# A change to a kernel

A Trainium2 kernel in raw Bass for eight cores. Each change is traced through the code before it is run; then its result is given, and at the end why.

## The inputs

From the reference program:

~~~python
kernel_name = 'mk_macaron_d1_jaxref_1024_1c3033'
def setup_inputs(seed: int = 0):
    np.random.seed(seed)
    _w = jnp.asarray
    def _L0_attn_setup():
        import jax, jax.numpy as jnp
        import numpy as np
        D_MODEL = 1024
        N_HEADS = 16
        D_HEAD = D_MODEL // N_HEADS
        SEQ = 4096
        BATCH = 1
        key = jax.random.key(seed)
        kx, kq, kk, kv, ko = jax.random.split(key, 5)
        scale = (1.0 / D_MODEL) ** 0.5
        return {'x': jax.random.normal(kx, (BATCH, SEQ, D_MODEL), dtype=jnp.float32), 'W_Q': jax.random.normal(kq, (D_MODEL, D_MODEL), dtype=jnp.float32) * scale, 'W_K': jax.random.normal(kk, (D_MODEL, D_MODEL), dtype=jnp.float32) * scale, 'W_V': jax.random.normal(kv, (D_MODEL, D_MODEL), dtype=jnp.float32) * scale, 'W_o': jax.random.normal(ko, (D_MODEL, D_MODEL), dtype=jnp.float32) * scale}
    _L0_attn_in = _L0_attn_setup()
    def _L0_ffn_setup():
        import jax, jax.numpy as jnp
        import numpy as np
        B, S, D, E = (4, 4096, 1024, 8)
        key = jax.random.key(seed)
        k1, k2, k3, k4, k5 = jax.random.split(key, 5)
        scale = 1.0 / np.sqrt(D)
        return {'x': jax.random.normal(k1, (B, S, D), dtype=jnp.float32), 'Wg': jax.random.normal(k2, (D, D), dtype=jnp.float32) * scale, 'bg': jnp.zeros((D,), dtype=jnp.float32), 'We': jax.random.normal(k3, (E, D, D), dtype=jnp.float32) * scale, 'be': jnp.zeros((E, D), dtype=jnp.float32)}
    _L0_ffn_in = _L0_ffn_setup()
    _d = {
        "L0_attn_x": _L0_attn_in["x"],
        "L0_attn_W_Q": _L0_attn_in["W_Q"],
        "L0_attn_W_K": _L0_attn_in["W_K"],
        "L0_attn_W_V": _L0_attn_in["W_V"],
        "L0_attn_W_o": _L0_attn_in["W_o"],
        "L0_ffn_Wg": _L0_ffn_in["Wg"],
        "L0_ffn_bg": _L0_ffn_in["bg"],
        "L0_ffn_We": _L0_ffn_in["We"],
        "L0_ffn_be": _L0_ffn_in["be"],
    }
    _x0 = _d["L0_attn_x"]
    _d["L0_attn_x"] = jax.random.normal(jax.random.fold_in(jax.random.key(seed), 1), (4, 4096, 1024), dtype=_x0.dtype)
    del _x0
    return _d
~~~

## The kernel

This version passes the check below. Parts that the changes do not touch are left out, as marked.

~~~python
import contextlib
import numpy as np
import concourse.bass as bass
import concourse.mybir as mybir
from concourse.bass_utils import run_bass_kernel_spmd
from concourse.bass_core_rust import IndirectOffsetOnAxis
F32 = mybir.dt.float32
BF16 = mybir.dt.bfloat16
F16 = mybir.dt.float16
U32 = mybir.dt.uint32
AX = mybir.AxisListType.X
AF = mybir.ActivationFunctionType
ALU = mybir.AluOpType
B, S, D, H, DH, E = 4, 4096, 1024, 16, 64, 8
NT = S // 128
NOWN = NT // 2
EXP_SHIFT = 20.0
LN_EPS = 1e-5
NEG_BIG = -1e30
SKIP = 65536
X_SCALE = 1024.0
W_TOP = 16384.0
def build_masks(role):
    k = np.arange(128)[:, None]
    q = np.arange(128)[None, :]
    tri = np.where(k > q, NEG_BIG, 0.0)
    blk = np.full((128, 128), NEG_BIG if role == 0 else 0.0)
    return np.ascontiguousarray(np.concatenate([tri, blk], axis=1).astype(np.float32))
class Program:
    def __init__(self, nc):
        self.nc = nc
        self.parts = []
        self.sems = []
        self.end = nc.alloc_semaphore("phase_end")
        self.clear = nc.alloc_semaphore("phase_clear")
    def sem(self, name):
        s = self.nc.alloc_semaphore(name)
        self.sems.append(s)
        return s
    def phase(self, sp, pe, act, dve, pool):
        self.parts.append((sp, pe, act, dve, pool, self.sems))
        for s in self.sems:
            self.nc.release_semaphore(s)
        self.sems = []
    def run(self, e, which):
        for i, part in enumerate(self.parts):
            part[which](e)
            e.drain().then_inc(self.end, 1)
            e.wait_ge(self.end, 5 * (i + 1))
            if which == 4:
                for s in part[5]:
                    e.sem_clear(s)
                e.drain().then_inc(self.clear, 1)
            e.wait_ge(self.clear, i + 1)
def build_program():
    nc = bass.Bass("TRN2", target_bir_lowering=False)
    def din(name, shape):
        return nc.dram_tensor(name, shape, F32, kind="ExternalInput").ap()
    def scratch(name, shape, dt=F32):
        return nc.dram_tensor(name, shape, dt, kind="Internal").ap()
# ... lines 61 to 70 left out
    out_d = nc.dram_tensor("out_d", [NOWN * 128, D], F32, kind="ExternalOutput").ap()
# ... lines 72 to 80 left out
    def const(name, a):
        return nc.inline_tensor(np.ascontiguousarray(a, dtype=np.float32), name=name).ap()
# ... lines 83 to 92 left out
    A = nc.alloc_sbuf_tensor
# ... lines 94 to 109 left out
    PS = [nc.alloc_psum_tensor(f"ps{i}", [128, 1024], F32) for i in range(4)]
# ... lines 111 to 113 left out
    def sem(name):
        return prog.sem(name)
    def sems(name, n):
        return [prog.sem(f"{name}{i}") for i in range(n)]
    def pool_sems(name, n):
        return [nc.alloc_semaphore(f"{name}{i}") for i in range(n)]
# ... lines 120 to 124 left out
        def sp(e):
            for sb, src in consts:
                e.dma_start(out=sb[:], in_=src).then_inc(s_cst, 16)
        def dve(e):
            e.wait_ge(s_cst, 16 * len(consts))
            e.tensor_copy(out=idb[:], in_=id32[:])
            e.tensor_copy(out=maskb[:], in_=maskf[:])
            e.memset(quarter[:, 0:32], 1.0)
            e.memset(quarter[:, 32:128], 0.0)
        def none(e):
            pass
        prog.phase(sp, none, none, dve, none)
    def phase_ffn(tag, src_d, dst_d, ntiles, split):
# ... lines 138 to 140 left out
        def T(name, shape, dt=F32):
            return fs.enter_context(nc.sbuf_tensor(tag + name, shape, dt))
# ... lines 143 to 156 left out
        exps = T("exps", [128, D], BF16)
        bns = [T(f"bns{i}", [128, 12]) for i in range(2)]
        mv = T("mv", [128, ntiles * 2])
        lnvar = T("lnvar", [128, ntiles])
        sume = T("sume", [128, ntiles])
        rec = T("rec", [128, ntiles])
        mx8 = [T(f"mx8{i}", [128, 8]) for i in range(2)]
        nmx = [T(f"nmx{i}", [128, 1]) for i in range(2)]
        mi8 = [T(f"mi8{i}", [128, 8], U32) for i in range(2)]
        eu = [T(f"eu{i}", [128, 1], U32) for i in range(2)]
        ef = [T(f"ef{i}", [128, 1]) for i in range(2)]
        oh = T("oh", [128, ntiles * 8])
        cnt = T("cnt", [128, (ntiles + 1) * 8])
        val = T("val", [128, ntiles * 4])
        cmp_e = T("cmpe", [128, 8 * ntiles])
        tl = T("tl", [128, 8])
        end = T("end", [128, 8])
        base = T("base", [128, 8])
        place = T("place", [128, ntiles * 8])
        slot = T("slot", [128, ntiles])
        ge = T("ge", [128, ntiles * (nb + 1)])
        toh = T("toh", [128, ntiles * nb])
        sdiv = T("sdiv", [128, ntiles])
        pmod = T("pmod", [128, ntiles])
        cmp_b = T("cmpb", [128, nb * 8])
        eb = T("eb", [128, nb])
        same = T("same", [128, nb])
        bsel = T("bsel", [128, nb])
        wsel = T("wsel", [128, nb])
        bidx = T("bidx", [128, nb], U32)
        widx = [T(f"widx{g}", [128, nb], U32) for g in range(4)]
        poh = [T(f"poh{i}", [128, 128]) for i in range(2)]
        tval = [T(f"tval{i}", [128, nb * 4]) for i in range(2)]
        gidx = T("gidx", [128, nb], U32)
        gfl = T("gfl", [128, nb])
        empty = T("empty", [128, nb])
        sfl = T("sfl", [128, nb])
        sidx = T("sidx", [128, nb], U32)
        stat = T("stat", [128, nb * 4])
        xg = [T(f"xg{i}", [128, D]) for i in range(4)]
        xe = [T(f"xe{i}", [128, D]) for i in range(2)]
        eh = [T(f"eh{i}", [128, D], BF16) for i in range(2)]
        el = [T(f"el{i}", [128, D], BF16) for i in range(2)]
        ho = [T(f"ho{i}", [128, D]) for i in range(2)]
        fs.close()
        def v3(t, b):
            return t[:].rearrange("p (a b) -> p a b", b=b)
        wst = [we[:, i * 4096:(i + 1) * 4096].bitcast(F32) for i in range(2)]
        wpt = [we[:, (2 + i) * 4096:(3 + i) * 4096] for i in range(2)]
        mv3, oh3, cnt3, val3 = v3(mv, 2), v3(oh, 8), v3(cnt, 8), v3(val, 4)
        toh3, ge3, stat3 = v3(toh, nb), v3(ge, nb + 1), v3(stat, 4)
        def g(name):
            return sem(tag + "_" + name)
        s_wg = sems(tag + "_wg", 4)
        s_x = sems(tag + "_x", 3)
        s_bn, s_ag, s_lv, s_rs, s_xn = g("bn"), g("ag"), g("lv"), g("rs"), g("xn")
        s_tp, s_xT, s_gm, s_lg, s_mx = g("tp"), g("xT"), g("gm"), g("lg"), g("mx")
        s_ng, s_mi, s_eu, s_ef, s_oh, s_c, s_se = [g(n) for n in ("ng", "mi", "eu", "ef", "oh", "c", "se")]
        s_rt, s_ro, s_wi, s_po, s_tv, s_om, s_gi = [g(n) for n in ("rt", "ro", "wi", "po", "tv", "om", "gi")]
        e_x, e_w = pool_sems(tag + "_ex", 4), pool_sems(tag + "_ew", 4)
        e_b, e_sc = pool_sems(tag + "_eb", 1)[0], pool_sems(tag + "_esc", 2)
        wg32 = we[:].bitcast(F32)
        s_xl, s_mr = g("xl"), g("mr")
        s_am, s_a1, s_at, s_tp1, s_tb, s_ws = [g(n) for n in ("am", "a1", "at", "tp1", "tb", "ws")]
        s_gh, s_gl, s_gs = g("gh"), g("gl"), g("gs")
        w_in = sems(tag + "_win", 2)
        w_hi, w_lo = g("whi"), g("wlo")
        w_out = pool_sems(tag + "_wout", 2) if split else None
        e_xl = g("exl")
        e_xn, e_tp, e_xT, e_mm, e_ad, e_rl, e_fi = [g("e" + n) for n in ("xn", "tp", "xT", "mm", "ad",
                                                                          "rl", "fi")]
        def sp(e):
            def x_load(t):
                if t >= 3:
                    e.wait_ge(s_xn, t - 2)
                e.dma_start(out=xt[t % 3][:], in_=src_d[t * 128:(t + 1) * 128, :]).then_inc(s_x[t % 3], 16)
            def w_load(j):
                if j >= 2:
                    e.wait_ge(w_lo, j - 1)
                e.dma_start(out=wst[j % 2], in_=we_rows[j * 128:(j + 1) * 128, :]).then_inc(w_in[j % 2], 16)
            x_load(0)
            for q in range(4):
                if split:
                    e.dma_start(out=wg32[:, q * 2048:(q + 1) * 2048].rearrange("p (c d) -> p c d", c=2),
                                in_=wg_in[q * 256:(q + 1) * 256, :].rearrange(
                                    "(c p) d -> p c d", p=128)).then_inc(s_wg[q], 16)
                else:
                    e.dma_start(out=wg[:, q * 4096:(q + 1) * 4096],
                                in_=wgp_d[:, q * 4096:(q + 1) * 4096]).then_inc(s_wg[q], 16)
            if split:
                x_load(1)
                x_load(2)
                e.wait_ge(s_gl, 4)
                e.dma_start(out=wgp_d, in_=wg[:]).then_inc(s_gs, 16)
            for t in range(1, ntiles):
                if t >= 3 or not split:
                    x_load(t)
                if split:
                    w_load(t - 1)
            if split:
                w_load(ntiles - 1)
                e.wait_ge(s_gs, 16)
        def pe(e):
            def gate_transposes(t):
                e.wait_ge(s_xn, t + 1)
                if t >= 2:
                    e.wait_ge(s_xl, t - 1)
                for c in range(8):
                    ins = e.transpose(out=PS[t % 2][:, c * 128:(c + 1) * 128],
                                      in_=xln[t % 2][:, c * 128:(c + 1) * 128], identity=id32[:])
                ins.then_inc(s_tp, 1)
            def gate_logits(t):
                e.wait_ge(s_xl, t + 1)
                if t >= 2:
                    e.wait_ge(s_lg, t - 1)
                for c in range(8):
                    if t == 0 and c % 2 == 0:
                        if split:
                            e.wait_ge(s_gl, c // 2 + 1)
                        else:
                            e.wait_ge(s_wg[c // 2], 16)
                    for n in range(2):
                        o = PS[2 + t % 2][:, n * 512:(n + 1) * 512]
                        h, l = xh[t % 2][:, c * 128:(c + 1) * 128], xl[t % 2][:, c * 128:(c + 1) * 128]
                        at = (c // 2) * 4096 + (c % 2) * 1024 + n * 512
                        wh, wl = wg[:, at:at + 512], wg[:, at + 2048:at + 2560]
                        e.matmul(o, h, wh, start=(c == 0), stop=False)
                        e.matmul(o, h, wl, start=False, stop=False)
                        ins = e.matmul(o, l, wh, start=False, stop=(c == 7))
                ins.then_inc(s_gm, 1)
            def greatest():
                e.wait_ge(s_a1, 1)
                e.transpose(out=PS[3][0:1, 0:128], in_=amax1[:], identity=id32[:]).then_inc(s_at, 1)
                e.wait_ge(s_tp1, 1)
                e.matmul(PS[3][:, 512:513], ones128[0:1, :], top1[:], start=True, stop=True).then_inc(s_tb, 1)
            def route():
                e.wait_ge(s_c, ntiles + 1)
                e.wait_ge(s_xl, ntiles)
                e.matmul(PS[0][:, 512:520], ones128[:], cnt3[:, ntiles, :], start=True, stop=True)
                e.matmul(PS[0][:, 0:ntiles * 8], before128[:], oh[:], start=True, stop=False)
                e.matmul(PS[0][:, 0:ntiles * 8], ones128[:], cnt[:, 0:ntiles * 8], start=False,
                         stop=True).then_inc(s_rt, 1)
                for t in range(ntiles):
                    e.wait_ge(s_po, t + 1)
                    e.wait_ge(s_tv, t + 1)
                    e.matmul(PS[1][:, 0:nb * 4], poh[t % 2][:], tval[t % 2][:], start=(t == 0),
                             stop=(t == ntiles - 1)).then_inc(s_om, 1)
            def tile_transposes(s):
                e.wait_ge(e_xn, s + 1)
                if s == 0:
                    e.wait_ge(s_ro, 1)
                if s == 1:
                    e.wait_ge(s_gi, 1)
                if s >= 2:
                    e.wait_ge(e_xl, s - 1)
                for c in range(8):
                    ins = e.transpose(out=PS[s % 2][:, c * 128:(c + 1) * 128],
                                      in_=xe[s % 2][:, c * 128:(c + 1) * 128], identity=id32[:])
                ins.then_inc(e_tp, 1)
            def tile_products(s):
                e.wait_ge(e_xl, s + 1)
                if s < 2:
                    e.wait_ge(s_lg, ntiles)
                else:
                    e.wait_ge(e_rl, s - 1)
                for q in range(4):
                    e.wait_ge(e_w[q], 16 * (s + 1))
                    for c in (2 * q, 2 * q + 1):
                        for n in range(2):
                            o = PS[2 + s % 2][:, n * 512:(n + 1) * 512]
                            xh = eh[s % 2][:, c * 128:(c + 1) * 128]
                            xl = el[s % 2][:, c * 128:(c + 1) * 128]
                            at = q * 4096 + (c % 2) * 1024 + n * 512
                            wh, wl = we[:, at:at + 512], we[:, at + 2048:at + 2560]
                            e.matmul(o, xh, wh, start=(c == 0), stop=False)
                            e.matmul(o, xh, wl, start=False, stop=False)
                            ins = e.matmul(o, xl, wh, start=False, stop=(c == 7))
                    ins.then_inc(e_mm, 1)
            gate_transposes(0)
            if split:
                greatest()
            for t in range(ntiles):
                if t + 1 < ntiles:
                    gate_transposes(t + 1)
                gate_logits(t)
            route()
            tile_transposes(0)
            for s in range(nb):
                if s + 1 < nb:
                    tile_transposes(s + 1)
                tile_products(s)
        def act(e):
            def deviation(t):
                e.wait_ge(s_ag, t + 1)
                e.activation(out=lnvar[:, t:t + 1], in_=mv[:, 2 * t + 1:2 * t + 2], func=AF.Ln,
                             bias=eps_ap).then_inc(s_lv, 1)
                e.wait_ge(s_lv, t + 1)
                e.activation(out=val3[:, t, 3:4], in_=lnvar[:, t:t + 1], func=AF.Exp,
                             scale=-0.5).then_inc(s_rs, 1)
                e.wait_ge(s_mr, t + 1)
                if t >= 2:
                    e.wait_ge(s_tp, t - 1)
                e.activation(out=xln[t % 2][:], in_=xt[t % 3][:], func=AF.Identity, bias=mrs[:, t:t + 1],
                             scale=val3[:, t, 3:4]).then_inc(s_xn, 1)
            def gate_copy(t):
                e.wait_ge(s_tp, t + 1)
                if t >= 2:
                    e.wait_ge(s_gm, t - 1)
                e.activation(out=xh[t % 2][:], in_=PS[t % 2][:], func=AF.Copy, scale=X_SCALE).then_inc(s_xT, 1)
            def gate_weight(q):
                e.wait_ge(s_ws, 1)
                e.activation(out=wg[:, q * 4096:q * 4096 + 2048], in_=wg32[:, q * 2048:(q + 1) * 2048],
                             func=AF.Copy, scale=wscale[:]).then_inc(s_gh, 1)
            def gate_exp(t):
                e.wait_ge(s_ng, t + 1)
                if t >= 1:
                    e.wait_ge(s_se, t)
                e.activation(out=exps[:], in_=lg[t % 2][:], func=AF.Exp, bias=nmx[t % 2][:],
                             accum_out=sume[:, t:t + 1]).then_inc(s_se, 1)
            def tile_copy(s):
                e.wait_ge(e_tp, s + 1)
                if s >= 2:
                    e.wait_ge(e_mm, 4 * (s - 1))
                e.activation(out=eh[s % 2][:], in_=PS[s % 2][:], func=AF.Copy).then_inc(e_xT, 1)
            def tile_relu(s):
                e.wait_ge(e_ad, s + 1)
                if s >= 2:
                    e.wait_ge(e_sc[s % 2], 16 * (s // 2))
                e.activation(out=ho[s % 2][:], in_=PS[2 + s % 2][:], func=AF.Relu,
                             scale=stat3[:, s, 1:2]).then_inc(e_rl, 1)
            def weight_high(j):
                e.wait_ge(w_in[j % 2], 16 * (j // 2 + 1))
                if j >= 2:
                    e.wait_ge(w_out[j % 2], 16 * (j // 2))
                e.activation(out=wpt[j % 2][:, 0:2048], in_=wst[j % 2], func=AF.Copy).then_inc(w_hi, 1)
            deviation(0)
            deviation(1)
            gate_copy(0)
            if split:
                for q in range(4):
                    gate_weight(q)
            for t in range(ntiles):
                if t + 2 < ntiles:
                    deviation(t + 2)
                if t + 1 < ntiles:
                    gate_copy(t + 1)
                if split:
                    weight_high(t)
                gate_exp(t)
            tile_copy(0)
            for s in range(nb):
                if s + 1 < nb:
                    tile_copy(s + 1)
                tile_relu(s)
        def dve(e):
            def gate_norm(t):
                b = t % 2
                e.wait_ge(s_x[t % 3], 16 * (t // 3 + 1))
                if t >= 2:
                    e.wait_ge(s_ag, t - 1)
                e.bn_stats(out=bns[b][:, 0:6], in_=xt[t % 3][:, 0:512])
                e.bn_stats(out=bns[b][:, 6:12], in_=xt[t % 3][:, 512:1024]).then_inc(s_bn, 1)
                e.wait_ge(s_bn, t + 1)
                e.bn_aggr(out=mv[:, 2 * t:2 * t + 2], in_=bns[b][:]).then_inc(s_ag, 1)
                e.wait_ge(s_rs, t + 1)
                e.scalar_tensor_tensor(out=mrs[:, t:t + 1], in0=mv[:, 2 * t:2 * t + 1], scalar=-1.0,
                                       in1=val3[:, t, 3:4], op0=ALU.mult, op1=ALU.mult).then_inc(s_mr, 1)
            def gate_low(t):
                b = t % 2
                e.wait_ge(s_xT, t + 1)
                if t >= 2:
                    e.wait_ge(s_gm, t - 1)
                e.scalar_tensor_tensor(out=xl[b][:], in0=PS[b][:], scalar=X_SCALE, in1=xh[b][:],
                                       op0=ALU.mult, op1=ALU.subtract).then_inc(s_xl, 1)
            def gate_weight():
                for q in range(4):
                    e.wait_ge(s_wg[q], 16)
                    e.tensor_reduce(out=amax[:, q:q + 1], in_=wg32[:, q * 2048:(q + 1) * 2048], axis=AX,
                                    op=ALU.max, apply_absolute_value=True).then_inc(s_am, 1)
                e.wait_ge(s_am, 4)
                e.tensor_reduce(out=amax1[:], in_=amax[:], axis=AX, op=ALU.max).then_inc(s_a1, 1)
                e.wait_ge(s_at, 1)
                e.tensor_reduce(out=top1[:], in_=PS[3][0:1, 0:128], axis=AX, op=ALU.max).then_inc(s_tp1, 1)
                e.wait_ge(s_tb, 1)
                e.tensor_scalar_max(out=topr[:], in0=PS[3][:, 512:513], scalar1=1e-30).then_inc(s_am, 1)
                e.wait_ge(s_am, 5)
                e.tensor_scalar_mul(out=wback[:], in0=topr[:], scalar1=1.0 / (W_TOP * X_SCALE))
                e.reciprocal(out=wscale[:], in_=topr[:]).then_inc(s_am, 1)
                e.wait_ge(s_am, 6)
                e.tensor_scalar_mul(out=wscale[:], in0=wscale[:], scalar1=W_TOP).then_inc(s_ws, 1)
                e.wait_ge(s_ws, 1)
                for q in range(4):
                    e.wait_ge(s_gh, q + 1)
                    e.scalar_tensor_tensor(out=wg[:, q * 4096 + 2048:(q + 1) * 4096],
                                           in0=wg32[:, q * 2048:(q + 1) * 2048], scalar=wscale[:],
                                           in1=wg[:, q * 4096:q * 4096 + 2048], op0=ALU.mult,
                                           op1=ALU.subtract).then_inc(s_gl, 1)
            def gate_choice(t):
                b = t % 2
                e.wait_ge(s_gm, t + 1)
                if t >= 2:
                    e.wait_ge(s_se, t - 1)
                    e.wait_ge(s_mi, t - 1)
                e.scalar_tensor_tensor(out=lg[b][:], in0=PS[2 + b][:], scalar=wback[:], in1=bg_sb[:],
                                       op0=ALU.mult, op1=ALU.add).then_inc(s_lg, 1)
                e.wait_ge(s_lg, t + 1)
                e.max(out=mx8[b][:], in_=lg[b][:]).then_inc(s_mx, 1)
                e.wait_ge(s_mx, t + 1)
                e.tensor_scalar_mul(out=nmx[b][:], in0=mx8[b][:, 0:1], scalar1=-1.0).then_inc(s_ng, 1)
                if t >= 2:
                    e.wait_ge(s_eu, t - 1)
                e.max_index(out=mi8[b][:], in_max=mx8[b][:], in_values=lg[b][:]).then_inc(s_mi, 1)
                e.wait_ge(s_mi, t + 1)
                if t >= 2:
                    e.wait_ge(s_ef, t - 1)
                e.tensor_single_scalar(out=eu[b][:], in_=mi8[b][:, 0:1], scalar=E - 1,
                                       op=ALU.bitwise_and).then_inc(s_eu, 1)
                e.wait_ge(s_eu, t + 1)
                if t >= 2:
                    e.wait_ge(s_oh, t - 1)
                e.tensor_copy(out=ef[b][:], in_=eu[b][:]).then_inc(s_ef, 1)
                e.wait_ge(s_ef, t + 1)
                e.tensor_single_scalar(out=oh3[:, t, :], in_=iota_s[:, 0:8], scalar=ef[b][:],
                                       op=ALU.is_equal).then_inc(s_oh, 1)
                e.wait_ge(s_oh, t + 1)
                e.wait_ge(s_c, t + 1)
                e.tensor_add(out=cnt3[:, t + 1, :], in0=cnt3[:, t, :], in1=oh3[:, t, :]).then_inc(s_c, 1)
            def route():
                e.wait_ge(s_se, ntiles)
                e.tensor_copy(out=val3[:, :, 0], in_=tokno[:, 0:ntiles])
                e.tensor_copy(out=val3[:, :, 2], in_=mv3[:, :, 0])
                e.reciprocal(out=rec[:], in_=sume[:]).then_inc(s_ro, 1)
                e.wait_ge(s_rt, 1)
                e.tensor_tensor(out=v3(cmp_e, ntiles),
                                in0=PS[0][:, 512:520].unsqueeze(2).broadcast_to([128, 8, ntiles]),
                                in1=steps[:, 0:ntiles].unsqueeze(1).broadcast_to([128, 8, ntiles]),
                                op=ALU.is_gt).then_inc(s_ro, 1)
                e.wait_ge(s_ro, 2)
                e.tensor_scalar_mul(out=val3[:, :, 1], in0=rec[:], scalar1=0.5)
                e.tensor_reduce(out=tl[:], in_=v3(cmp_e, ntiles), axis=AX, op=ALU.add).then_inc(s_ro, 1)
                e.wait_ge(s_ro, 3)
                e.tensor_tensor_scan(out=end[:], data0=tl[:], data1=tl[:], initial=0.0, op0=ALU.add,
                                     op1=ALU.bypass).then_inc(s_ro, 1)
                e.wait_ge(s_ro, 4)
                e.tensor_tensor(out=v3(cmp_b, 8), in0=end[:].unsqueeze(1).broadcast_to([128, nb, 8]),
                                in1=iota_s[:, 0:nb].unsqueeze(2).broadcast_to([128, nb, 8]), op=ALU.is_le)
# ... lines 503 to 509 left out
                e.tensor_tensor(out=same[:, 1:nb], in0=eb[:, 1:nb], in1=eb[:, 0:nb - 1],
                                op=ALU.is_equal).then_inc(s_ro, 1)
                e.wait_ge(s_ro, 8)
                e.scalar_tensor_tensor(out=bsel[:], in0=same[:], scalar=float(SKIP), in1=eb[:],
                                       op0=ALU.mult, op1=ALU.add).then_inc(s_ro, 1)
                e.wait_ge(s_ro, 9)
                e.tensor_copy(out=bidx[:], in_=bsel[:])
                e.tensor_scalar(out=wsel[:], in0=bsel[:], scalar1=512.0, scalar2=iota_p[:, 0:1],
                                op0=ALU.mult, op1=ALU.add).then_inc(s_ro, 1)
                e.wait_ge(s_ro, 10)
                for q in range(4):
                    ins = e.tensor_scalar_add(out=widx[q][:], in0=wsel[:], scalar1=128.0 * q)
                ins.then_inc(s_wi, 1)
                e.scalar_tensor_tensor(out=v3(place, 8),
                                       in0=base[:].unsqueeze(1).broadcast_to([128, ntiles, 8]),
                                       scalar=128.0,
                                       in1=PS[0][:, 0:ntiles * 8].rearrange("p (a b) -> p a b", b=8),
                                       op0=ALU.mult, op1=ALU.add).then_inc(s_ro, 1)
                e.wait_ge(s_ro, 11)
                e.tensor_mul(out=place[:], in0=place[:], in1=oh[:]).then_inc(s_ro, 1)
                e.wait_ge(s_ro, 12)
                e.tensor_reduce(out=slot[:], in_=v3(place, 8), axis=AX, op=ALU.add).then_inc(s_ro, 1)
                e.wait_ge(s_ro, 13)
                e.tensor_tensor(out=ge3[:, :, 0:nb + 1],
                                in0=slot[:].unsqueeze(2).broadcast_to([128, ntiles, nb + 1]),
                                in1=steps[:, 0:nb + 1].unsqueeze(1).broadcast_to([128, ntiles, nb + 1]),
                                op=ALU.is_ge).then_inc(s_ro, 1)
                e.wait_ge(s_ro, 14)
                e.tensor_sub(out=toh3[:], in0=ge3[:, :, 0:nb], in1=ge3[:, :, 1:nb + 1])
                e.tensor_reduce(out=sdiv[:], in_=ge3[:, :, 1:nb + 1], axis=AX, op=ALU.add).then_inc(s_ro, 1)
                e.wait_ge(s_ro, 15)
                e.scalar_tensor_tensor(out=pmod[:], in0=sdiv[:], scalar=-128.0, in1=slot[:],
                                       op0=ALU.mult, op1=ALU.add).then_inc(s_ro, 1)
                e.wait_ge(s_ro, 16)
                for t in range(ntiles):
                    if t >= 2:
                        e.wait_ge(s_om, t - 1)
                    e.tensor_single_scalar(out=poh[t % 2][:], in_=iota_c[:], scalar=pmod[:, t:t + 1],
                                           op=ALU.is_equal).then_inc(s_po, 1)
                    e.tensor_tensor(out=v3(tval[t % 2], 4),
                                    in0=toh3[:, t, :].unsqueeze(2).broadcast_to([128, nb, 4]),
                                    in1=val3[:, t, :].unsqueeze(1).broadcast_to([128, nb, 4]),
                                    op=ALU.mult).then_inc(s_tv, 1)
                e.wait_ge(s_om, ntiles)
                e.tensor_copy(out=stat[:], in_=PS[1][:, 0:nb * 4]).then_inc(s_ro, 1)
                e.wait_ge(s_ro, 17)
                e.tensor_scalar(out=gfl[:], in0=stat3[:, :, 0], scalar1=-1.0, scalar2=0.0, op0=ALU.add,
                                op1=ALU.max)
                e.tensor_single_scalar(out=empty[:], in_=stat3[:, :, 0], scalar=0.0,
                                       op=ALU.is_equal).then_inc(s_ro, 1)
                e.wait_ge(s_ro, 18)
                e.tensor_copy(out=gidx[:], in_=gfl[:]).then_inc(s_gi, 1)
                e.tensor_scalar(out=sfl[:], in0=empty[:], scalar1=float(SKIP), scalar2=-1.0,
                                op0=ALU.mult, op1=ALU.add).then_inc(s_ro, 1)
                e.wait_ge(s_ro, 19)
                e.tensor_add(out=sfl[:], in0=sfl[:], in1=stat3[:, :, 0]).then_inc(s_ro, 1)
                e.wait_ge(s_ro, 20)
                e.tensor_copy(out=sidx[:], in_=sfl[:]).then_inc(s_gi, 1)
            def tile_norm(s):
                e.wait_ge(e_x[s % 4], 16 * (s // 4 + 1))
                if s >= 2:
                    e.wait_ge(e_tp, s - 1)
                e.tensor_scalar(out=xe[s % 2][:], in0=xg[s % 4][:], scalar1=stat3[:, s, 2:3],
                                scalar2=stat3[:, s, 3:4], op0=ALU.subtract,
                                op1=ALU.mult).then_inc(e_xn, 1)
            def weight_low(j):
                e.wait_ge(w_hi, j + 1)
                e.tensor_sub(out=wpt[j % 2][:, 2048:4096], in0=wst[j % 2],
                             in1=wpt[j % 2][:, 0:2048]).then_inc(w_lo, 1)
            def tile_low(s):
                e.wait_ge(e_xT, s + 1)
                if s >= 2:
                    e.wait_ge(e_mm, 4 * (s - 1))
                e.tensor_sub(out=el[s % 2][:], in0=PS[s % 2][:], in1=eh[s % 2][:]).then_inc(e_xl, 1)
            def tile_sum(s):
                e.wait_ge(e_mm, 4 * (s + 1))
                e.wait_ge(e_b, 16 * (s + 1))
                e.tensor_add(out=PS[2 + s % 2][:], in0=PS[2 + s % 2][:], in1=beb[:]).then_inc(e_ad, 1)
                e.wait_ge(e_rl, s + 1)
                e.tensor_add(out=ho[s % 2][:], in0=ho[s % 2][:], in1=xg[s % 4][:]).then_inc(e_fi, 1)
            e.memset(cnt[:, 0:8], 0.0).then_inc(s_c, 1)
            gate_norm(0)
            gate_norm(1)
            gate_low(0)
            if split:
                gate_weight()
            for t in range(ntiles):
                if t + 2 < ntiles:
                    gate_norm(t + 2)
                if t + 1 < ntiles:
                    gate_low(t + 1)
                gate_choice(t)
                if split:
                    weight_low(t)
            route()
            tile_norm(0)
            tile_norm(1)
            tile_low(0)
            for s in range(nb):
                if s + 2 < nb:
                    tile_norm(s + 2)
                if s + 1 < nb:
                    tile_low(s + 1)
                tile_sum(s)
        def pool(e):
            def weights(s, q):
                if s >= 1:
                    e.wait_ge(e_mm, 4 * (s - 1) + q + 1)
                    e.wait_ge(e_w[q], 16 * s)
                e.indirect_dma_start(
                    out=we[:, q * 4096:(q + 1) * 4096], out_offset=None, in_=we_d,
                    in_offset=IndirectOffsetOnAxis(ap=widx[q][:, s:s + 1], axis=0),
                    bounds_check=last_row, oob_is_err=False).then_inc(e_w[q], 16)
            def bias(s):
                if s >= 1:
                    e.wait_ge(e_ad, s)
                e.indirect_dma_start(
                    out=beb[:], out_offset=None, in_=be_in,
                    in_offset=IndirectOffsetOnAxis(ap=bidx[:, s:s + 1], axis=0),
                    bounds_check=last_bias, oob_is_err=False).then_inc(e_b, 16)
            def rows(s):
                if s >= 4:
                    e.wait_ge(e_fi, s - 3)
                e.indirect_dma_start(
                    out=xg[s % 4][:], out_offset=None, in_=src_d,
                    in_offset=IndirectOffsetOnAxis(ap=gidx[:, s:s + 1], axis=0)).then_inc(e_x[s % 4], 16)
            def results(s):
                e.wait_ge(e_fi, s + 1)
                e.indirect_dma_start(
                    out=dst_d, out_offset=IndirectOffsetOnAxis(ap=sidx[:, s:s + 1], axis=0),
                    in_=ho[s % 2][:], in_offset=None, bounds_check=last_token,
                    oob_is_err=False).then_inc(e_sc[s % 2], 16)
            last_row, last_bias, last_token = [e.to_reg(n - 1) for n in (E * 512, E, ntok)]
            if split:
                for j in range(ntiles):
                    e.wait_ge(w_lo, j + 1)
                    e.dma_start(out=we_d[j * 128:(j + 1) * 128, :], in_=wpt[j % 2]).then_inc(w_out[j % 2], 16)
                for b in range(2):
                    e.wait_ge(w_out[b], 16 * (ntiles // 2))
            e.wait_ge(s_wi, 1)
            for q in range(4):
                weights(0, q)
            bias(0)
            e.wait_ge(s_gi, 1)
            for s in range(3):
                rows(s)
            e.wait_ge(s_gi, 2)
            for s in range(nb):
                if s + 1 < nb:
                    weights(s + 1, 0)
                    weights(s + 1, 1)
                if s >= 1:
                    results(s - 1)
                if s + 3 < nb:
                    rows(s + 3)
                if s + 1 < nb:
                    weights(s + 1, 2)
                    weights(s + 1, 3)
                    bias(s + 1)
            results(nb - 1)
            for b in range(2):
                e.wait_ge(e_sc[b], 16 * ((nb + 1 - b) // 2))
        prog.phase(sp, pe, act, dve, pool)
    def phase_kvq():
        fs = contextlib.ExitStack()
        def T(name, shape, dt=F32):
            return fs.enter_context(nc.sbuf_tensor("b" + name, shape, dt))
        names = ("wv", "wk", "wq")
        wh = {w: T(w + "h", [128, 8 * D], BF16) for w in names}
        wl = {w: T(w + "l", [128, 8 * D], BF16) for w in names}
        stage = T("stage", [128, 3 * 2048])
        vb = T("vb", [128, H * 512], BF16)
        xt = [T(f"xt{i}", [128, D]) for i in range(3)]
        xln = [T(f"xln{i}", [128, D]) for i in range(2)]
        xh = [T(f"xh{i}", [128, 4 * D], BF16) for i in range(2)]
# ... lines 685 to 703 left out
        def sp(e):
            def x_load(t):
                if t >= 3:
                    e.wait_ge(b_xn, t - 2)
                e.dma_start(out=xt[t % 3][:], in_=x1_d[t * 128:(t + 1) * 128, :]).then_inc(b_x[t % 3], 16)
            for t in range(3):
                x_load(t)
            for j, (w, q) in enumerate(chunks):
                if j == 3:
                    x_load(3)
                if j >= 3:
                    e.wait_ge(b_wl, j - 2)
# ... lines 716 to 719 left out
            for t in range(4, NT):
                x_load(t)
        def pe(e):
            def transposes(t):
                e.wait_ge(b_xn, t + 1)
                if t >= 1:
                    e.wait_ge(b_xl, t)
                for c in range(8):
                    ins = e.transpose(out=PS[0][:, c * 128:(c + 1) * 128],
                                      in_=xln[t % 2][:, c * 128:(c + 1) * 128], identity=id32[:])
                ins.then_inc(b_tp, 1)
            def values(t):
# ... lines 732 to 735 left out
                for n in range(2):
                    o = PS[1 + t % 2][:, n * 512:(n + 1) * 512]
                    for c in range(8):
                        if t == 0 and n == 0 and c % 2 == 0:
                            e.wait_ge(b_wl, c // 2 + 1)
                        h = xh[g % 2][:, i * 1024 + c * 128:i * 1024 + (c + 1) * 128]
# ... lines 742 to 764 left out
            for g in range(ng):
# ... lines 766 to 769 left out
                for c8 in range(8):
                    features(g, c8, "wk", 0)
                    if c8 % 2 == 1 and g + 1 < ng:
                        transposes(4 * (g + 1) + c8 // 2)
                if g == 0:
# ... lines 775 to 777 left out
        def act(e):
            def weight(j):
                w, q = chunks[j]
                e.wait_ge(b_st[j % 3], 16 * (j // 3 + 1))
                e.activation(out=wh[w][:, q * 2048:(q + 1) * 2048],
                             in_=stage[:, (j % 3) * 2048:(j % 3) * 2048 + 2048],
                             func=AF.Copy).then_inc(b_wh, 1)
            def deviation(t):
                e.wait_ge(b_ag, t + 1)
                e.activation(out=lnvar[:, t:t + 1], in_=mv[:, 2 * t + 1:2 * t + 2], func=AF.Ln,
                             bias=eps_ap).then_inc(b_lv, 1)
                e.wait_ge(b_lv, t + 1)
                e.activation(out=rs[:, t:t + 1], in_=lnvar[:, t:t + 1], func=AF.Exp,
                             scale=-0.5).then_inc(b_rs, 1)
            def x_high(t):
                g, i = t // 4, t % 4
                e.wait_ge(b_tp, t + 1)
                if g >= 2:
                    e.wait_ge(b_om, 16 * (g - 1))
                e.activation(out=xh[g % 2][:, i * 1024:(i + 1) * 1024], in_=PS[0][:],
                             func=AF.Copy).then_inc(b_xh, 1)
            def v_high(t):
                g, i = t // 4, t % 4
                e.wait_ge(b_vm, t + 1)
                if i == 0 and g >= 1:
                    e.wait_ge(b_vs, 16 * g)
                e.activation(out=vb4[:, :, i, 0:64],
                             in_=PS[1 + t % 2][:].rearrange("p (h c) -> p h c", c=64),
                             func=AF.Copy).then_inc(b_vh, 1)
            def out_high(g, c8, own):
                n = g * 16 + c8 + 8 * own
                e.wait_ge(b_om, n + 1)
                if c8 == 0 and g >= 1:
                    e.wait_ge(b_qs if own else b_ks, 32 * g)
                width = 256 if own else 512
                buf = qbh if own else kbh
                e.activation(out=buf[:, c8 * width:(c8 + 1) * width],
                             in_=PS[3][:, (n % 2) * 512:(n % 2) * 512 + width],
                             func=AF.Copy).then_inc(b_oh, 1)
            deviation(0)
            deviation(1)
            for t in range(4):
                x_high(t)
                weight(t)
                if t + 2 < 4:
                    deviation(t + 2)
            for g in range(ng):
                for i in range(4):
                    if g == 0:
                        weight(4 + 2 * i)
                        weight(5 + 2 * i)
                    if i == 3 and g + 1 < ng:
                        deviation(4 * (g + 1))
                    v_high(4 * g + i)
                for c8 in range(8):
                    if c8 % 2 == 1 and g + 1 < ng:
                        t = 4 * (g + 1) + c8 // 2
                        if c8 < 7:
                            deviation(t + 1)
                        out_high(g, c8, 0)
                        x_high(t)
# ... lines 839 to 842 left out
        def dve(e):
            def weight(j):
                w, q = chunks[j]
                e.wait_ge(b_wh, j + 1)
                cols = slice(q * 2048, (q + 1) * 2048)
                e.tensor_sub(out=wl[w][:, cols], in0=stage[:, (j % 3) * 2048:(j % 3) * 2048 + 2048],
                             in1=wh[w][:, cols]).then_inc(b_wl, 1)
# ... lines 850 to 863 left out
            def x_low(t):
                g, i = t // 4, t % 4
                e.wait_ge(b_xh, t + 1)
                if g >= 2:
                    e.wait_ge(b_om, 16 * (g - 1))
                cols = slice(i * 1024, (i + 1) * 1024)
                e.tensor_sub(out=xl[g % 2][:, cols], in0=PS[0][:], in1=xh[g % 2][:, cols]).then_inc(b_xl, 1)
            def v_low(t):
                i = t % 4
                e.wait_ge(b_vh, t + 1)
                e.tensor_sub(out=vb4[:, :, i, 64:128],
                             in0=PS[1 + t % 2][:].rearrange("p (h c) -> p h c", c=64),
                             in1=vb4[:, :, i, 0:64]).then_inc(b_vl, 1)
            def out_low(g, c8, own):
                n = g * 16 + c8 + 8 * own
                e.wait_ge(b_oh, n + 1)
                if c8 == 0 and g >= 1:
                    e.wait_ge(b_qs if own else b_ks, 32 * g)
                width = 256 if own else 512
                hi, lo = (qbh, qbl) if own else (kbh, kbl)
                cols = slice(c8 * width, (c8 + 1) * width)
                e.tensor_sub(out=lo[:, cols], in0=PS[3][:, (n % 2) * 512:(n % 2) * 512 + width],
                             in1=hi[:, cols]).then_inc(b_ol, 1)
# ... lines 887 to 893 left out
            for g in range(ng):
                for i in range(4):
                    if g == 0:
                        weight(4 + 2 * i)
                        weight(5 + 2 * i)
                    if i == 3 and g + 1 < ng:
                        norm(4 * (g + 1))
                    v_low(4 * g + i)
                for c8 in range(8):
                    if c8 % 2 == 1 and g + 1 < ng:
                        t = 4 * (g + 1) + c8 // 2
                        if c8 < 7:
# ... lines 906 to 929 left out
    def phase_attention(attT, wo_sb):
        fs = contextlib.ExitStack()
        def T(name, shape, dt=F32):
            return fs.enter_context(nc.sbuf_tensor("a" + name, shape, dt))
        NQ = NOWN * 128
# ... lines 935 to 956 left out
        def first_col(w, m):
            return max(0, m - 4 * w) * 128
        def cols(t, w, m):
            return t[:].rearrange("p (b q) -> p b q", b=2)[:, :, first_col(w, m):512]
        def out_ps(g):
            return PS[2][:, (g % 2) * 512:(g % 2) * 512 + 512]
        def sum_ps(g):
            return PS[3][:, (g % 2) * 512:(g % 2) * 512 + 512]
        def sp(e):
            def head(h):
                b, c, r = h % 2, h // 2, (h % 2) * 64
                if h >= 2:
                    e.wait_ge(a_o, last[(h - 2, 3)] + 1)
                for i, src in enumerate((kh_d, kl_d)):
                    e.dma_start(out=k2[b][i * 64:(i + 1) * 64, :], in_=src[c, r:r + 64, :]).then_inc(a_k[b], 16)
                for buf, src in ((qh, qh_d), (ql, ql_d)):
                    for i in range(2):
                        e.dma_start(out=buf[b][i * 64:(i + 1) * 64, :],
                                    in_=src[c, r:r + 64, :]).then_inc(a_q[b], 16)
                e.dma_start(out=v2[b][:], in_=v_d[h]).then_inc(a_v[b], 16)
# ... lines 977 to 983 left out
        def pe(e):
# ... lines 985 to 1002 left out
            def values(n):
# ... lines 1004 to 1011 left out
                for j in range(2):
                    v = v2[h % 2][:, (2 * m + j) * 128:(2 * m + j + 1) * 128]
                    o = out_ps(g)[:, c0:512]
                    e.matmul(o, v, ph[n % 6][:, j * 512 + c0:j * 512 + 512], start=(m == 0 and j == 0),
                             stop=False, skip_group_check=True)
                    ins = e.matmul(o, v, pl[n % 6][:, j * 512 + c0:j * 512 + 512], start=False,
                                   stop=(m == 4 * w + 3 and j == 1), skip_group_check=True)
                ins.then_inc(a_o, 1)
            def part_sums(n):
                h, w, m = pairs[n]
                g, c0 = h * 4 + w, first_col(w, m)
                if m == 0 and g >= 2:
                    e.wait_ge(a_lr, g - 1)
                for i, (buf, j) in enumerate(((ph, 0), (ph, 1), (pl, 0), (pl, 1))):
                    moving = buf[n % 6][:, j * 512 + c0:j * 512 + 512]
                    if m == 0 and i == 0:
                        ins = e.matmul(sum_ps(g)[:, c0:512], quarter[:], moving, start=True, stop=False,
                                       skip_group_check=True)
# ... lines 1030 to 1034 left out
            def row_sums(g):
                e.wait_ge(a_ss, g + 1)
                e.matmul(sum_ps(g)[0:64, :], first32[:, 0:64], ssum[:], start=True, stop=True).then_inc(a_r, 1)
# ... lines 1038 to 1050 left out
            def exps(n):
                h, w, m = pairs[n]
                e.wait_ge(a_s, n + 1)
                if n >= 3:
                    e.wait_ge(a_pl, n - 2)
                    e.wait_ge(a_h0, n - 2)
                    e.wait_ge(a_h1, n - 2)
                e.activation(out=cols(p32[n % 3], w, m), in_=cols(PS[n % 2], w, m), func=AF.Exp,
                             scale=0.125, bias=shift_ap).then_inc(a_p, 1)
            def high(n):
                h, w, m = pairs[n]
                c0 = first_col(w, m)
                e.wait_ge(a_p, n + 1)
                if n >= 6:
                    e.wait_ge(a_ps, (n - 6) // 2 + 1)
                e.activation(out=ph[n % 6][:, c0:512], in_=p32[n % 3][:, c0:512],
                             func=AF.Copy).then_inc(a_h0, 1)
            def sums(g):
                e.wait_ge(a_ps, (last[(g // 4, g % 4)] + 1) // 2)
                if g >= 1:
                    e.wait_ge(a_r, g)
                e.activation(out=ssum[:], in_=sum_ps(g), func=AF.Copy).then_inc(a_ss, 1)
# ... lines 1073 to 1096 left out
            def parts(n):
                h, w, m = pairs[n]
                e.wait_ge(a_p, n + 1)
                if n >= 6:
                    e.wait_ge(a_ps, (n - 6) // 2 + 1)
                c0 = first_col(w, m)
                e.tensor_copy(out=ph[n % 6][:, 512 + c0:1024],
                              in_=p32[n % 3][:, 512 + c0:1024]).then_inc(a_h1, 1)
                e.wait_ge(a_h0, n + 1)
                e.wait_ge(a_h1, n + 1)
                e.tensor_sub(out=cols(pl[n % 6], w, m), in0=cols(p32[n % 3], w, m),
                             in1=cols(ph[n % 6], w, m)).then_inc(a_pl, 1)
            def finish(g):
                h, w = g // 4, g % 4
                r = (h % 2) * 64
                e.wait_ge(a_ol, g + 1)
                if g >= 1:
                    e.wait_ge(a_at, g)
                e.tensor_add(out=osum[:], in0=out_ps(g)[0:64, :], in1=olow[:]).then_inc(a_os, 1)
                e.wait_ge(a_os, g + 1)
                e.wait_ge(a_rc, g + 1)
                q0 = (h // 2) * NQ + w * 512
                e.tensor_mul(out=attT[r:r + 64, q0:q0 + 512], in0=osum[:], in1=rec[:]).then_inc(a_at, 1)
# ... lines 1120 to 1124 left out
        def none(e):
            pass
        prog.phase(sp, pe, act, dve, none)
    def phase_out(attT, wo_sb):
        fs = contextlib.ExitStack()
        def T(name, shape, dt=F32):
            return fs.enter_context(nc.sbuf_tensor("o" + name, shape, dt))
# ... lines 1132 to 1136 left out
        def sp(e):
            for j in range(NOWN):
                b = j % 2
                if j >= 2:
                    e.wait_ge(o_ad, j - 1)
                e.dma_start(out=x1b[b][:], in_=x1_d[2 * j * 128:(2 * j + 1) * 128, :]).then_inc(o_x[b], 16)
        def pe(e):
            for j in range(NOWN):
                b = j % 2
                if j >= 2:
                    e.wait_ge(o_ad, j - 1)
                for n in range(2):
                    for c in range(8):
                        ins = e.matmul(PS[b][:, n * 512:(n + 1) * 512],
                                       attT[:, c * 2048 + j * 128:c * 2048 + (j + 1) * 128],
                                       wo_sb[:, c * 1024 + n * 512: c * 1024 + n * 512 + 512],
                                       start=(c == 0), stop=(c == 7))
                ins.then_inc(o_mm, 1)
        def dve(e):
            for j in range(NOWN):
                b = j % 2
                e.wait_ge(o_x[b], 16 * (j // 2 + 1))
                e.wait_ge(o_mm, j + 1)
                if j >= 2:
                    e.wait_ge(o_s[b], 16 * (j // 2))
                e.tensor_add(out=x2b[b][:], in0=x1b[b][:], in1=PS[b][:]).then_inc(o_ad, 1)
        def pool(e):
            for j in range(NOWN):
                b = j % 2
                e.wait_ge(o_ad, j + 1)
                e.dma_start(out=x2_d[j * 128:(j + 1) * 128, :], in_=x2b[b][:]).then_inc(o_s[b], 16)
            for b in range(2):
                e.wait_ge(o_s[b], 16 * (NOWN // 2))
        def none(e):
            pass
# ... lines 1172 to 1175 left out
    with contextlib.ExitStack() as kept:
        attT = kept.enter_context(nc.sbuf_tensor("attT", [128, 8 * NOWN * 128], F32))
        wo_sb = kept.enter_context(nc.sbuf_tensor("wo_sb", [128, 8 * D], F32))
# ... lines 1179 to 1183 left out
        def _(e):
            prog.run(e, 0)
        @block.tensor
        def _(e):
            prog.run(e, 1)
        @block.scalar
        def _(e):
            prog.run(e, 2)
        @block.vector
        def _(e):
            prog.run(e, 3)
        @block.gpsimd
        def _(e):
            prog.run(e, 4)
# ... lines 1198 to 1227 left out
def gather_output(results):
    out = np.empty((B, S, D), np.float32)
    for c in range(8):
        b, r = c // 2, c % 2
        sh = np.asarray(results[c]["out_d"]).reshape(NOWN, 128, D)
        for j in range(NOWN):
            g = 2 * j + r
            out[b, g * 128:(g + 1) * 128, :] = sh[j]
    return out
def kernel(**inputs):
    nc = build_program()
    in_maps = stage_inputs(inputs)
    res = run_bass_kernel_spmd(nc, in_maps, core_ids=list(range(8)))
    return gather_output(res.results)
~~~

## The check

Each version is built for the chip and then run in the instruction-level simulator with its race detector on. The run must end, and the outputs must be finite and agree with the reference within bounds. A version can fail by a data race, a semaphore race, a deadlock, NaN or inf, wrong values, a read of memory that it has not written, or a refusal by the build. The simulator fills memory that was never written with NaN and refuses most reads of bytes that still belong to an earlier tile.

## Change 1, to the kernel above

~~~diff
--- before.py
+++ after.py
@@ -235,6 +235,8 @@
                     e.wait_ge(w_lo, j - 1)
                 e.dma_start(out=wst[j % 2], in_=we_rows[j * 128:(j + 1) * 128, :]).then_inc(w_in[j % 2], 16)
             x_load(0)
+            x_load(1)
+            x_load(2)
             for q in range(4):
                 if split:
                     e.dma_start(out=wg32[:, q * 2048:(q + 1) * 2048].rearrange("p (c d) -> p c d", c=2),
@@ -244,12 +246,10 @@
                     e.dma_start(out=wg[:, q * 4096:(q + 1) * 4096],
                                 in_=wgp_d[:, q * 4096:(q + 1) * 4096]).then_inc(s_wg[q], 16)
             if split:
-                x_load(1)
-                x_load(2)
                 e.wait_ge(s_gl, 4)
                 e.dma_start(out=wgp_d, in_=wg[:]).then_inc(s_gs, 16)
             for t in range(1, ntiles):
-                if t >= 3 or not split:
+                if t >= 3:
                     x_load(t)
                 if split:
                     w_load(t - 1)
@@ -353,6 +353,7 @@
                 e.wait_ge(s_lv, t + 1)
                 e.activation(out=val3[:, t, 3:4], in_=lnvar[:, t:t + 1], func=AF.Exp,
                              scale=-0.5).then_inc(s_rs, 1)
+            def normalise(t):
                 e.wait_ge(s_mr, t + 1)
                 if t >= 2:
                     e.wait_ge(s_tp, t - 1)
@@ -389,20 +390,25 @@
                 if j >= 2:
                     e.wait_ge(w_out[j % 2], 16 * (j // 2))
                 e.activation(out=wpt[j % 2][:, 0:2048], in_=wst[j % 2], func=AF.Copy).then_inc(w_hi, 1)
-            deviation(0)
-            deviation(1)
+            for t in range(2):
+                deviation(t)
+                normalise(t)
+            deviation(2)
             gate_copy(0)
             if split:
                 for q in range(4):
                     gate_weight(q)
-            for t in range(ntiles):
-                if t + 2 < ntiles:
-                    deviation(t + 2)
+            for t in range(ntiles + 1):
                 if t + 1 < ntiles:
                     gate_copy(t + 1)
-                if split:
+                if t + 2 < ntiles:
+                    normalise(t + 2)
+                if split and t < ntiles:
                     weight_high(t)
-                gate_exp(t)
+                if t >= 1:
+                    gate_exp(t - 1)
+                if t + 3 < ntiles:
+                    deviation(t + 3)
             tile_copy(0)
             for s in range(nb):
                 if s + 1 < nb:
@@ -418,6 +424,7 @@
                 e.bn_stats(out=bns[b][:, 6:12], in_=xt[t % 3][:, 512:1024]).then_inc(s_bn, 1)
                 e.wait_ge(s_bn, t + 1)
                 e.bn_aggr(out=mv[:, 2 * t:2 * t + 2], in_=bns[b][:]).then_inc(s_ag, 1)
+            def gate_offset(t):
                 e.wait_ge(s_rs, t + 1)
                 e.scalar_tensor_tensor(out=mrs[:, t:t + 1], in0=mv[:, 2 * t:2 * t + 1], scalar=-1.0,
                                        in1=val3[:, t, 3:4], op0=ALU.mult, op1=ALU.mult).then_inc(s_mr, 1)
@@ -588,19 +595,24 @@
                 e.wait_ge(e_rl, s + 1)
                 e.tensor_add(out=ho[s % 2][:], in0=ho[s % 2][:], in1=xg[s % 4][:]).then_inc(e_fi, 1)
             e.memset(cnt[:, 0:8], 0.0).then_inc(s_c, 1)
-            gate_norm(0)
-            gate_norm(1)
+            for t in range(2):
+                gate_norm(t)
+                gate_offset(t)
+            gate_norm(2)
             gate_low(0)
             if split:
                 gate_weight()
-            for t in range(ntiles):
+            for t in range(ntiles + 1):
                 if t + 2 < ntiles:
-                    gate_norm(t + 2)
+                    gate_offset(t + 2)
+                if t >= 1:
+                    gate_choice(t - 1)
                 if t + 1 < ntiles:
                     gate_low(t + 1)
-                gate_choice(t)
-                if split:
-                    weight_low(t)
+                if t + 3 < ntiles:
+                    gate_norm(t + 3)
+                if split and t >= 1:
+                    weight_low(t - 1)
             route()
             tile_norm(0)
             tile_norm(1)
~~~

### Trace

1. The hunks, in order.
 - `sp`, first hunk: `x_load(1)` and `x_load(2)` move ahead of the four `wg` loads, in both modes. Touches `xt[1]`, `xt[2]`, `s_x[1]`, `s_x[2]`.
 - `sp`, second hunk: the old placing of those loads goes; the loop loads x only for t >= 3, and `w_load(t - 1)` stays after it.
 - `act`, first hunk: `deviation` is split; its Identity half becomes `normalise` (`s_mr`, `s_tp`, `xln`, `s_xn`).
 - `act`, second hunk: the loop has ntiles + 1 trips: copy t+1, normalise t+2, weight_high t, exp t-1, deviation t+3.
 - `dve`, first hunk: `gate_norm` is split; the `mrs` half becomes `gate_offset` (`s_rs`, `s_mr`).
 - `dve`, second hunk: ntiles + 1 trips: offset t+2, choice t-1, low t+1, norm t+3, weight_low t-1.

2. Are the moved x loads safe? `x_load` waits only under `if t >= 3`, so loads 0, 1 and 2 fill three different buffers and three different semaphores, with no earlier owner inside this phase. Loads 3 and up still hold `e.wait_ge(s_xn, t - 2)`: load 3 needs `s_xn` 1, the end of `normalise(0)`, the last reader of `xt[0]`. The `bn_stats` reads come before it through `s_bn`, `s_ag`, `s_rs` and `s_mr`. Tiles 1 and 2 are loaded once each in both modes, since the loop now starts x at 3. This closes on `e.wait_ge(s_xn, t - 2)`.

3. Does the prologue run in the split phase? DVE runs norm 0, offset 0, norm 1, offset 1, norm 2, low 0, `gate_weight`. ACT runs deviation 0, normalise 0, deviation 1, normalise 1, deviation 2, copy 0, four weight copies.
 - offset 0 wants `s_rs` 1, from deviation 0, which wants `s_ag` 1, from norm 0. normalise 0 wants `s_mr` 1, from offset 0.
 - norm 2 wants `s_ag` 1 and `s_x[2]` 16; both come early. deviation 2 wants `s_ag` 3, from norm 2.
 - copy 0 wants `s_tp` 1, and the PE gives it after `s_xn` 1. low 0 wants `s_xT` 1.
 - `gate_weight` wants `s_at` and `s_tb` from `greatest()`, which the PE reaches after `gate_transposes(0)`. ACT waits at `s_ws`, DVE then at `s_gh`. `s_gl` reaches 4.
 
 Every producer is ahead, so the prologue ends.

4. DVE trip t = 0 is offset 2, low 1, norm 3. offset 2 wants `s_rs` 3, given by deviation 2. low 1 wants `s_xT` 2: ACT's copy 1 wants `s_tp` 2, and transposes 1 wants only `s_xn` 2. norm 3 wants `e.wait_ge(s_x[t % 3], 16 * (t // 3 + 1))`, which is `s_x[0]` at 32, so `x_load(3)` must have been issued. On SP, after `s_gl` 4 and the store of `wgp_d`, come t = 1 with `w_load(0)`, t = 2 with `w_load(1)`, and t = 3 with `x_load(3)`. The first two have no wait on `w_lo`, and `x_load(3)` wants `s_xn` 1. Trip 0 finishes. ACT's trip 0 is copy 1, normalise 2 (`s_mr` 3, `s_tp` 1), weight_high 0 (`w_in[0]` 16) and deviation 3 (`s_ag` 4). All four are met, and `w_hi` reaches 1.

5. DVE trip t = 1 is offset 3, choice 0, low 2, norm 4, weight_low 0.
 - offset 3 wants `s_rs` 4, from deviation 3.
 - choice 0 wants `s_gm` 1: logits 0 wants `s_xl` 1 and `s_gl` 4, and sits after transposes 1. Met.
 - low 2 wants `s_xT` 3 and `s_gm` 1: ACT's copy 2 wants `s_tp` 3; transposes 2 wants `s_xn` 3 and `s_xl` 1. Met.
 - norm 4 wants `s_x[1]` at 16 * (4 // 3 + 1) = 32. Load 1 gave 16; the other 16 can come only from `x_load(4)`.

 Does SP reach `x_load(4)`? In SP's trip t = 3, `x_load(3)` is followed by `w_load(2)`, which begins `if j >= 2:` and `e.wait_ge(w_lo, j - 1)`, so it wants `w_lo` 1. Only in trip t = 4 does `x_load(4)` follow. The wait stands on SP's own stream, so nothing after it is issued.

 Who gives `w_lo` 1? Only `weight_low(j)`, with `.then_inc(w_lo, 1)`, and its first call is `weight_low(0)`. In the new loop that is `if split and t >= 1:` and `weight_low(t - 1)`, the last item of DVE's trip 1, behind `gate_norm(4)`.

 The circle: DVE stands in norm 4 for `s_x[1]` = 32; that needs SP's `x_load(4)`; SP stands in `w_load(2)` for `w_lo` = 1; that needs DVE's `weight_low(0)`, behind norm 4. Neither moves.

6. Could some other path break the circle? `s_x[1]` is raised only by `x_load`, and `w_lo` only by `weight_low`. DVE is one in-order stream, so `weight_low(0)` cannot pass norm 4. ACT cannot help: weight_high 0 has finished, and `w_hi` is not what is missing. Pool waits at `e.wait_ge(w_lo, 1)` itself. The old order had no such knot: there norm 4 came in trip t = 2, after `weight_low(0)` in trip 0 and `weight_low(1)` in trip 1. The lag of one for `weight_low` and the lead of three for the norm made it.

7. Is a split phase run at all, with at least five tiles? The call sites are left out. However, the printed non-split branch reads `wgp_d`, which is written under `if split`, and `we_d` is filled by Pool only under `if split`; so a split phase is needed. Its ntiles is a tile count of a sequence, with NT = 32 and NOWN = 16; five is exceeded either way. The hang needs only tile 4.

8. The remaining places, briefly.
 - The non-split mode has no `w_load`; SP then issues x loads alone, each on `s_xn` t-2, and this circle is absent.
 - `normalise(t)` overwrites `xln[t % 2]` after `e.wait_ge(s_tp, t - 1)`, which covers transposes t-2.
 - `gate_exp(t - 1)` after normalise is ordered by `s_ng`; `lg[b]` is reused by choice t only after `s_se` t-1.
 - `PS[2 + t % 2]` is rewritten by logits t only after `s_lg` t-1, now raised one trip later, but choice t-2 stands before low t in DVE's stream. This closes.
 - Last trip, t = 32 if ntiles is 32: choice 31, exp 31 and weight_low 31 run; weight_high is held by `t < ntiles`. Counts are complete.
 - `bns[b]` in norm t is guarded by `s_ag` t-1, that is, bn_aggr t-2.

9. Weighing. No race or wrong read was found in the moved accesses. The wait circle of step 5 does not depend on timing: it follows from program order on SP and DVE alone, in the split phase's fifth tile. Every engine then halts, and the run cannot end. The forecast is a hang.

Verdict before the run: it deadlocks (chance of passing: 2 in 100).

### Result

The version deadlocked.

~~~text
DeadlockException: Deadlock detected!
simulate(): machine quiescent with 5 timeline(s) still parked — deadlock:
  Core 0: SP waits for DVE, DVE waits for SP.
  Core 0: SP is stuck at I-74 (EventSemaphore, just before kernel.py:236): fa_wlo (Sem159) is 0 and must be >= 1. DVE I-30315 (TensorTensor, kernel.py:584) would add 1, but comes 7 instructions after I-30308, where DVE is stuck; 31 more instructions would add to it.
  Core 0: DVE is stuck at I-30308 (EventSemaphore, just before kernel.py:423): fa_x1 (Sem108) is 16 and must be >= 32. SP I-77 (DMACopy, kernel.py:232) would add 16, but comes 3 instructions after I-74, where SP is stuck; 9 more instructions would add to it.
  Core 0: PL is stuck at I-37791 (EventSemaphore, just before kernel.py:658): fa_wlo (Sem159) is 0 and must be >= 1. DVE I-30315 (TensorTensor, kernel.py:584) would add 1, but comes 7 instructions after I-30308, where DVE is stuck; 31 more instructions would add to it.
  Core 0: ACT is stuck at I-22718 (EventSemaphore, just before kernel.py:351): fa_ag (Sem111) is 4 and must be >= 5. DVE I-30313 (BNStatsAggregate, kernel.py:426) would add 1, but comes 5 instructions after I-30308, where DVE is stuck; 27 more instructions would add to it.
  Core 0: PE is stuck at I-678 (EventSemaphore, just before kernel.py:265): fa_xn (Sem114) is 4 and must be >= 5. ACT I-22727 (Activation, kernel.py:360) would add 1, but comes 9 instructions after I-22718, where ACT is stuck; 27 more instructions would add to it.
~~~

## Trying a fix

Step 5 of the trace found this. SP at I-74 needs fa_wlo 1, due from DVE's I-30315, weight_low(0). DVE at I-30308, gate_norm(4), needs fa_x1 at 32, due from SP's I-77, x_load(4). weight_low must precede that norm.

~~~diff
--- before.py
+++ after.py
@@ -610,8 +610,8 @@
                 if t + 1 < ntiles:
                     gate_low(t + 1)
+                if split and t >= 1:
+                    weight_low(t - 1)
                 if t + 3 < ntiles:
                     gate_norm(t + 3)
-                if split and t >= 1:
-                    weight_low(t - 1)
             route()
             tile_norm(0)
~~~

On DVE, gate_norm(T) now follows weight_low(T-4), which raises w_lo to T-3. That is what w_load(T-2), the load in front of x_load(T), waits for. weight_low(t-1) needs weight_high(t-1), which ACT reaches one trip earlier without gate_norm(t+3). The swap changes no count and no buffer. The remaining risk is a race elsewhere in the staggered loop that the early deadlock hid, though the guards printed there appear complete. Chance of passing: 91 in 100.

The patched version passed the check.

The run confirms that the patched order ends and passes; it was not run on a chip. The patch cures the fault and keeps the norm three tiles ahead, but gives up issuing it before `weight_low(t - 1)`, so its start now also waits for `w_hi`. "weight_low must precede that norm" is too strong: on SP, holding every `w_load(j)` with j >= 2 back until after `x_load(j + 2)` would break the circle too. Holding back `w_load(2)` alone would only move it one tile on, to `w_load(3)` in front of `x_load(5)`.

## Why change 1 failed

The rule comes from the code: a wait holds everything behind it on its stream. `w_load(j)` needs weight_low(j-2), and `x_load(j + 2)` stands behind it. Before the change, norm j+2 ran in trip j, after weight_low(j-1), one release more than needed. A chip would hang as well (not run): the Trainium skill lists unsatisfiable semaphore waits as a cause of hangs.

The trace in hindsight. The forecast was right. Step 5 decided it, setting the two stops against each other with the values that the message prints, and step 6 showed that no other path breaks the circle.

Step 7 rested on left-out call sites; the stuck `fa` semaphores confirm that a split phase runs. The message's 31 further increments of `w_lo` besides I-30315 make 32 tiles there, the value step 8 took as a supposition. The patched version supports the closings in step 8 in the simulator: it leaves the ACT order unchanged and, on DVE, the order of offset, choice and low, and swaps only `weight_low` and the norm.

To carry over. When a software pipeline's consumer runs a load-dependent stage further ahead, or a releasing stage later, check that the in-order load queue issues each needed load before any wait whose release stands behind that consumer. Run the first trip in which the queue's guarded wait becomes active with real numbers.
